# A change to a kernel

A Trainium2 kernel in raw Bass. Each change is traced through the code before it is run; then its result is given, and at the end why.

## The inputs

From the reference program:

~~~python
kernel_name = 'mk_prb_d1_jaxref_r4_1e4857'
~~~

The reference program's inputs, by name, type and shape:

~~~text
L0_attn_x: float32 [16, 512, 256]
L0_attn_Wk: float32 [256, 256]
L0_attn_bk: float32 [256]
L0_attn_Wq: float32 [256, 256]
L0_attn_bq: float32 [256]
L0_attn_Wv: float32 [256, 256]
L0_attn_bv: float32 [256]
L0_ffn_W_r: float32 [256, 256]
L0_ffn_W_k: float32 [256, 256]
L0_ffn_W_v: float32 [256, 256]
L0_ffn_mu_r: float32 [256]
L0_ffn_mu_k: float32 [256]
~~~

## The kernel

This version passes the check below.

~~~python
import concourse.bass as bass
from concourse import mybir
from contextlib import ExitStack
def attention_and_channel_mix_kernel(nc, x, Wk, bk, Wq, bq, Wv, bv, Wr, Wkf, Wvf, mu_r, mu_k, out):
    F32 = mybir.dt.float32
    F32R = mybir.dt.float32r
    ALU = mybir.AluOpType
    ACT = mybir.ActivationFunctionType
    AX = mybir.AxisListType
    B, S, D = x.shape
    P = 128
    NT = S // P
    NC = D // P
    EPS = 1e-5
    UNIT = float(D) ** -0.5
    MASKED = -1e30
    PAIR = 2 * D
    LOOP = (1, B - 2)
    PROB_AT = {3: 0, 2: 512, 0: 896, 1: 1024}
    PROB_COLS = 1280
    PROB_GROUPS = ((0, 512), (512, 1024), (1024, 1280))
    PROB_TILES = ((3,), (2, 0), (1,))
    SCORES = {3: (0, 0), 2: (1, 0), 1: (2, 0), 0: (2, 256)}
    SCORE_ORDER = (3, 2, 1, 0)
    XT_BANK = (3, 4)
    T_BANK = (5, 4)
    KEY_BANK = (5, 6)
    PROB_BANK = (7, 0, 1)
    GATE_BANK = (2, 3)
    ATTN_BANK = (4, 5)
    FFN_BANK = (6, 7)
    V_BANK = (6, 7)
    ctx = ExitStack()
    with ctx:
        def sb(name, shape, dt=F32):
            return ctx.enter_context(nc.sbuf_tensor(name, shape, dt))
        def sem(name):
            return ctx.enter_context(nc.semaphore(name))
        x_all = sb("x_all", [P, B, NT, D])
        xn = sb("xn", [P, NT, D])
        xT = sb("xT", [P, NC, S + 2])
        x_hi, x_lo = sb("x_hi", [P, NC, S], F32R), sb("x_lo", [P, NC, S], F32R)
        x_first, t_first = sb("x_first", [P, NC, P]), sb("t_first", [P, NC, P])
        diff = sb("diff", [P, NC, S])
        mixk, mixr = sb("mixk", [P, NC, S]), sb("mixr", [P, NC, S])
        mixk_hi, mixk_lo = sb("mixk_hi", [P, NC, S], F32R), sb("mixk_lo", [P, NC, S], F32R)
        mixr_hi, mixr_lo = sb("mixr_hi", [P, NC, S], F32R), sb("mixr_lo", [P, NC, S], F32R)
        t_hi, t_lo = sb("t_hi", [P, NC, S], F32R), sb("t_lo", [P, NC, S], F32R)
        v_hi, v_lo = sb("v_hi", [P, NT, D], F32R), sb("v_lo", [P, NT, D], F32R)
        probs = sb("probs", [P, PROB_COLS])
        pT_hi, pT_lo = sb("pT_hi", [P, PROB_COLS], F32R), sb("pT_lo", [P, PROB_COLS], F32R)
        relu = sb("relu", [P, NC, S])
        act = sb("act", [P, NC, S])
        act_hi, act_lo = sb("act_hi", [P, NC, S], F32R), sb("act_lo", [P, NC, S], F32R)
        gate = sb("gate", [P, NT, D])
        attn = sb("attn", [P, NT, D])
        ffn = sb("ffn", [P, NT, D])
        y = sb("y", [P, NT, D])
        stats = sb("stats", [P, NT, 6])
        mv = sb("mv", [P, NT, 2])
        var_eps, rstd = sb("var_eps", [P, NT]), sb("rstd", [P, NT])
        neg_half = sb("neg_half", [P, NT])
        neg_max, row_sum, inv_sum = sb("neg_max", [P, NT]), sb("row_sum", [P, NT]), sb("inv_sum", [P, NT])
        ident = sb("ident", [P, P])
        mask = sb("mask", [P, 3 * P])
        ident_r, mask_r = sb("ident_r", [P, P], F32R), sb("mask_r", [P, 3 * P], F32R)
        raw = {n: sb(f"raw_{n}", [P, NC, D]) for n in ("q", "k", "v")}
        raw.update({"r": ffn[:, 0:2, :], "vf": ffn[:, 2:4, :], "kf": y[:, 0:2, :]})
        QKV = {"q": 0, "k": 1, "v": 2}
        bias, shift = sb("bias", [P, 3, NC]), sb("shift", [P, 3, NC])
        row_total, neg_mean_w = sb("row_total", [P, 3, NC]), sb("neg_mean_w", [P, 3, NC])
        mu = {n: sb(f"mu_{n}", [P, NC]) for n in ("r", "k")}
        scratch = {"q": gate[:, 0:2, :], "k": gate[:, 2:4, :], "v": attn[:, 0:2, :]}
        w_hi = {n: sb(f"w_hi_{n}", [P, NC, D], F32R) for n in ("m", "v", "kf", "r", "vf")}
        w_lo = {n: sb(f"w_lo_{n}", [P, NC, D], F32R) for n in ("m", "v", "kf", "r", "vf")}
        psum = ctx.enter_context(nc.psum_tensor("psum", [P, 8, 512], F32))
        def tile_of(banks, i):
            return psum[:, banks[i // 2], (i % 2) * D:(i % 2 + 1) * D]
        def score_tile(i, cols):
            bank, at = SCORES[i]
            return psum[:, bank, at:at + cols]
        def f32(ap):
            return ap.bitcast(F32)
        x_loaded = sem("x_loaded")
        x0_loaded = [sem(f"x0_loaded_{h}") for h in range(2)]
        y_stored = sem("y_stored")
        w_loaded = {n: sem(f"w_loaded_{n}") for n in ("q", "k", "v", "kf", "r", "vf")}
        b_loaded = {n: sem(f"b_loaded_{n}") for n in ("q", "k", "v")}
        mu_loaded = sem("mu_loaded")
        consts_ready, zeroed = sem("consts_ready"), sem("zeroed")
        stats_ready, mv_ready = sem("stats_ready"), sem("mv_ready")
        var_ready, rstd_ready = sem("var_ready"), sem("rstd_ready")
        xn_ready = sem("xn_ready")
        xT_ready = sem("xT_ready")
        xT_copied, x_hi_ready, x_lo_ready = sem("xT_copied"), sem("x_hi_ready"), sem("x_lo_ready")
        diff_ready = sem("diff_ready")
        mixk_ready, mixk_hi_ready, mixk_lo_ready = sem("mixk_ready"), sem("mixk_hi_ready"), sem("mixk_lo_ready")
        mixr_ready, mixr_hi_ready, mixr_lo_ready = sem("mixr_ready"), sem("mixr_hi_ready"), sem("mixr_lo_ready")
        t_ready, t_hi_ready, t_lo_ready = sem("t_ready"), sem("t_hi_ready"), sem("t_lo_ready")
        v_ready, v_hi_ready, v_lo_ready = sem("v_ready"), sem("v_hi_ready"), sem("v_lo_ready")
        scores_ready, max_ready, exp_ready = sem("scores_ready"), sem("max_ready"), sem("exp_ready")
        pT_ready, pT_hi_ready, pT_lo_ready = sem("pT_ready"), sem("pT_hi_ready"), sem("pT_lo_ready")
        inv_ready = sem("inv_ready")
        attn_ready, attn_added = sem("attn_ready"), sem("attn_added")
        key_ready, relu_ready = sem("key_ready"), sem("relu_ready")
        act_ready, act_hi_ready, act_lo_ready = sem("act_ready"), sem("act_hi_ready"), sem("act_lo_ready")
        gate_ready, tanh_ready = sem("gate_ready"), sem("tanh_ready")
        ffn_ready, ffn_gated = sem("ffn_ready"), sem("ffn_gated")
        y_ready = sem("y_ready")
        total_ready, mean_ready, shift_ready = sem("total_ready"), sem("mean_ready"), sem("shift_ready")
        w_shifted = {n: sem(f"w_shifted_{n}") for n in ("q", "k", "v")}
        w_ready, w_hi_ready, w_lo_ready = sem("w_ready"), sem("w_hi_ready"), sem("w_lo_ready")
        W_BANK = {"kf": 0, "r": 1, "vf": 2, "m": 5, "v": 6}
        W_SCALE = {"m": 1.0, "v": 1.0, "kf": 1.0, "r": 1.0, "vf": 0.5}
        W_AT = {n: i + 1 for i, n in enumerate(W_BANK)}
        block = ctx.enter_context(nc.Block())
        x_v = x.rearrange("b (t p) d -> b p t d", p=P)
        out_v = out.rearrange("b (t p) d -> b p t d", p=P)
        @block.sync
        def _(sp):
            for h in range(2):
                sp.dma_start(x_all[:, 0, 2 * h:2 * h + 2, :], x_v[0, :, 2 * h:2 * h + 2, :]).then_inc(x0_loaded[h], 16)
            def load_w(n, w_in):
                sp.dma_start(raw[n][:, :, :], w_in.rearrange("(o p) c -> p o c", p=P)).then_inc(w_loaded[n], 16)
            load_w("kf", Wkf)
            load_w("v", Wv)
            load_w("r", Wr)
            load_w("vf", Wvf)
            sp.dma_start(x_all[:, 1, :, :], x_v[1]).then_inc(x_loaded, 16)
            def turn(b, load, halves=1):
                if load:
                    sp.wait_ge(x_loaded, 16 * b + 16)
                    sp.dma_start(x_all[:, b + 2, :, :], x_v[b + 2]).then_inc(x_loaded, 16)
                k = NT // halves
                for h in range(halves):
                    sp.wait_ge(y_ready, 2 * b + 2 - (halves - 1 - h))
                    sp.dma_start(out_v[b, :, h * k:(h + 1) * k, :], y[:, h * k:(h + 1) * k, :]).then_inc(y_stored, 16)
            turn(0, load=True)
            with sp.Fori(*LOOP) as b:
                turn(b, load=True)
            turn(B - 2, load=False)
            turn(B - 1, load=False, halves=2)
            sp.wait_ge(y_stored, 16 * (B + 1))
        @block.tensor
        def _(pe):
            def three_passes(dst, parts, end=True):
                ops = []
                for (s_hi, s_lo), (m_hi, m_lo) in parts:
                    ops += [(s_hi, m_hi), (s_hi, m_lo), (s_lo, m_hi)]
                for n, (s, m) in enumerate(ops):
                    last = nc.tensor.matmul(dst, s, m, start=(n == 0), stop=end and n == len(ops) - 1,
                                            skip_group_check=not end)
                return last
            def halves(hi, lo, c, cols):
                return hi[:, c, cols], lo[:, c, cols]
            def transpose_x(b, first=False):
                pe.wait_ge(xn_ready, 4 * b + 4)
                if not first:
                    pe.wait_ge(tanh_ready, 2 * b - 2)
                for c in range(NC):
                    for i in range(NT):
                        last = nc.tensor.transpose(psum[:, XT_BANK[c], i * P:(i + 1) * P],
                                                   xn[:, i, c * P:(c + 1) * P], ident[:, :])
                    last.then_inc(xT_ready, 1)
            def project_t(b, first=False):
                pe.wait_ge(x_lo_ready, 2 * b + 2)
                pe.wait_ge(x_hi_ready, 2 * b + 2)
                for d in range(NC):
                    if not first:
                        pe.wait_ge(attn_added, 4 * b - 2 + 2 * d)
                    three_passes(psum[:, T_BANK[d], :], [
                        (halves(w_hi["m"], w_lo["m"], c, slice(d * P, (d + 1) * P)), halves(x_hi, x_lo, c, slice(0, S)))
                        for c in range(NC)]).then_inc(t_ready, 1)
            def project_v(b, first=False):
                for i in range(NT):
                    if i % 2 == 0 and not first:
                        pe.wait_ge(ffn_gated, 2 * b - 1 + i // 2)
                    last = three_passes(tile_of(V_BANK, i), [
                        (halves(x_hi, x_lo, c, slice(i * P, (i + 1) * P)), halves(w_hi["v"], w_lo["v"], c, slice(0, D)))
                        for c in range(NC)])
                    if i % 2 == 1:
                        last.then_inc(v_ready, 1)
            def transpose_w(n):
                for c in range(NC):
                    for o in range(NC):
                        last = nc.tensor.transpose(psum[:, W_BANK[n], c * D + o * P:c * D + (o + 1) * P],
                                                   raw[n][:, o, c * P:(c + 1) * P], ident[:, :])
                last.then_inc(w_ready, 1)
            pe.wait_ge(consts_ready, 4)
            for n in ("kf", "r", "vf"):
                pe.wait_ge(w_loaded[n], 16)
                transpose_w(n)
            transpose_x(0, first=True)
            pe.wait_ge(w_shifted["q"], 2)
            pe.wait_ge(w_shifted["k"], 2)
            for c in range(NC):
                for o in range(NC):
                    last = nc.tensor.matmul(psum[:, W_BANK["m"], c * D:(c + 1) * D], raw["k"][:, o, c * P:(c + 1) * P],
                                            raw["q"][:, o, :], start=(o == 0), stop=(o == NC - 1))
            last.then_inc(w_ready, 1)
            pe.wait_ge(w_shifted["v"], 2)
            transpose_w("v")
            pe.wait_ge(w_lo_ready, W_AT["m"])
            project_t(0, first=True)
            pe.wait_ge(w_lo_ready, W_AT["v"])
            project_v(0, first=True)
            pe.wait_ge(consts_ready, 6)
            def turn(b, following):
                pe.wait_ge(t_lo_ready, 2 * b + 2)
                for i in SCORE_ORDER:
                    if i == 1:
                        pe.wait_ge(tanh_ready, 2 * b)
                    if i > 0:
                        three_passes(score_tile(i, (i + 1) * P), [
                            (halves(x_hi, x_lo, c, slice(i * P, (i + 1) * P)), halves(t_hi, t_lo, c, slice(0, (i + 1) * P)))
                            for c in range(NC)], end=False)
                    else:
                        for c in range(NC):
                            nc.tensor.matmul(score_tile(0, P), x_first[:, c, :], t_first[:, c, :], start=False, stop=False,
                                             skip_group_check=True)
                    if i != 1:
                        bank, at = SCORES[max(i, 1)]
                        at += (max(i, 1) - (i > 1)) * P
                        which = slice(0, 2 * P) if i > 1 else slice(P, 3 * P)
                        nc.tensor.matmul(psum[:, bank, at:at + 2 * P], ident_r[:, :], mask_r[:, which], start=False,
                                         stop=True, skip_group_check=True).then_inc(scores_ready, 1)
                if following:
                    transpose_x(b + 1)
                pe.wait_ge(mixk_lo_ready, b + 1)
                pe.wait_ge(v_lo_ready, 2 * b + 1)
                for o in range(NC):
                    three_passes(psum[:, KEY_BANK[o], :], [
                        (halves(w_hi["kf"], w_lo["kf"], c, slice(o * P, (o + 1) * P)), halves(mixk_hi, mixk_lo, c, slice(0, S)))
                        for c in range(NC)]).then_inc(key_ready, 1)
                pe.wait_ge(v_lo_ready, 2 * b + 2)
                for g, tiles in enumerate(PROB_TILES):
                    if g == 0:
                        pe.wait_ge(exp_ready, 4 * b + 1)
                    if g == 1:
                        pe.wait_ge(exp_ready, 4 * b + 4)
                    for i in tiles:
                        for j in range(i + 1):
                            at = PROB_AT[i] + j * P
                            last = nc.tensor.transpose(psum[:, PROB_BANK[g], at % 512:at % 512 + P],
                                                       probs[:, at:at + P], ident[:, :])
                    last.then_inc(pT_ready, 1)
                pe.wait_ge(mixr_lo_ready, b + 1)
                if following:
                    pe.wait_ge(x_hi_ready, 2 * b + 4)
                for i in range(NT):
                    last = three_passes(tile_of(GATE_BANK, i), [
                        (halves(mixr_hi, mixr_lo, c, slice(i * P, (i + 1) * P)), halves(w_hi["r"], w_lo["r"], c, slice(0, D)))
                        for c in range(NC)])
                    if i % 2 == 1:
                        last.then_inc(gate_ready, 1)
                pe.wait_ge(relu_ready, 2 * b + 2)
                for n, i in enumerate((3, 2, 0, 1)):
                    if i > 0:
                        pe.wait_ge(pT_lo_ready, 3 * b + (3, 2, 1)[i - 1])
                    last = three_passes(tile_of(ATTN_BANK, i), [
                        ((pT_hi[:, PROB_AT[i] + j * P:PROB_AT[i] + (j + 1) * P], pT_lo[:, PROB_AT[i] + j * P:PROB_AT[i] + (j + 1) * P]),
                         (v_hi[:, j, :], v_lo[:, j, :])) for j in range(i + 1)])
                    if n % 2 == 1:
                        last.then_inc(attn_ready, 1)
                pe.wait_ge(act_lo_ready, 2 * b + 2)
                for i in range(NT):
                    last = three_passes(tile_of(FFN_BANK, i), [
                        (halves(act_hi, act_lo, c, slice(i * P, (i + 1) * P)), halves(w_hi["vf"], w_lo["vf"], c, slice(0, D)))
                        for c in range(NC)])
                    if i % 2 == 1:
                        last.then_inc(ffn_ready, 1)
                if following:
                    project_t(b + 1)
                    project_v(b + 1)
            turn(0, True)
            with pe.Fori(*LOOP) as b:
                turn(b, True)
            turn(B - 2, True)
            turn(B - 1, False)
        @block.scalar
        def _(sc):
            for n, w_in in (("q", Wq), ("k", Wk)):
                sc.dma_start(raw[n][:, :, :], w_in.rearrange("(o p) c -> p o c", p=P)).then_inc(w_loaded[n], 16)
            sc.preload_act_table(ACT.Exp)
            for n in ("q", "k", "v"):
                sc.wait_ge(w_loaded[n], 16)
                for o in range(NC):
                    nc.scalar.activation(scratch[n][:, o, :], raw[n][:, o, :], ACT.Copy,
                                         accum_out=row_total[:, QKV[n], o:o + 1]).then_inc(total_ready, 1)
            def copy_x(b):
                sc.wait_ge(mixr_ready, b)
                for c in range(NC):
                    sc.wait_ge(xT_ready, 2 * b + c + 1)
                    nc.scalar.activation(xT[:, c, 1:S + 1], psum[:, XT_BANK[c], :], ACT.Copy).then_inc(xT_copied, 1)
                    nc.scalar.activation(x_first[:, c, :], psum[:, XT_BANK[c], 0:P], ACT.Copy, bias=UNIT)
                    nc.scalar.activation(x_hi[:, c, :], psum[:, XT_BANK[c], :], ACT.Copy, bias=UNIT).then_inc(x_hi_ready, 1)
            def upper_mix(b, src, dst, src_ready, dst_ready, read):
                sc.wait_ge(src_ready, b + 1)
                sc.wait_ge(read, 2 * b)
                nc.scalar.activation(dst[:, :, :], src[:, :, :], ACT.Copy).then_inc(dst_ready, 1)
            def upper_t(b):
                for d in range(NC):
                    sc.wait_ge(t_ready, 2 * b + d + 1)
                    nc.scalar.activation(t_first[:, d, :], psum[:, T_BANK[d], 0:P], ACT.Copy)
                    nc.scalar.activation(t_hi[:, d, :], psum[:, T_BANK[d], :], ACT.Copy).then_inc(t_hi_ready, 1)
            def upper_v(b):
                for h in range(2):
                    sc.wait_ge(v_ready, 2 * b + h + 1)
                    nc.scalar.activation(v_hi[:, 2 * h:2 * h + 2, :], psum[:, V_BANK[h], :].rearrange("p (t d) -> p t d", d=D),
                                         ACT.Copy).then_inc(v_hi_ready, 1)
            def upper_w(n):
                sc.wait_ge(w_ready, W_AT[n])
                nc.scalar.activation(w_hi[n][:, :, :], psum[:, W_BANK[n], :].rearrange("p (c o) -> p c o", o=D),
                                     ACT.Copy, scale=W_SCALE[n]).then_inc(w_hi_ready, 1)
            upper_w("kf")
            upper_w("r")
            upper_w("vf")
            copy_x(0)
            upper_w("m")
            upper_w("v")
            upper_t(0)
            upper_v(0)
            upper_mix(0, mixk, mixk_hi, mixk_ready, mixk_hi_ready, key_ready)
            upper_mix(0, mixr, mixr_hi, mixr_ready, mixr_hi_ready, gate_ready)
            def turn(b, following):
                for n, i in enumerate(SCORE_ORDER):
                    sc.wait_ge(max_ready, 3 * b + min(n, 2) + 1)
                    nc.scalar.activation(probs[:, PROB_AT[i]:PROB_AT[i] + (i + 1) * P], score_tile(i, (i + 1) * P), ACT.Exp,
                                         bias=neg_max[:, i:i + 1], accum_out=row_sum[:, i:i + 1]).then_inc(exp_ready, 1)
                if following:
                    copy_x(b + 1)
                sc.wait_ge(act_ready, 2 * b)
                for o in range(NC):
                    sc.wait_ge(key_ready, 2 * b + o + 1)
                    nc.scalar.activation(relu[:, o, :], psum[:, KEY_BANK[o], :], ACT.Relu).then_inc(relu_ready, 1)
                for g, (lo, hi) in enumerate(PROB_GROUPS):
                    sc.wait_ge(pT_ready, 3 * b + g + 1)
                    nc.scalar.activation(pT_hi[:, lo:hi], psum[:, PROB_BANK[g], 0:hi - lo], ACT.Copy).then_inc(pT_hi_ready, 1)
                for o in range(NC):
                    sc.wait_ge(act_ready, 2 * b + o + 1)
                    nc.scalar.activation(act_hi[:, o, :], act[:, o, :], ACT.Copy).then_inc(act_hi_ready, 1)
                sc.wait_ge(ffn_gated, 2 * b)
                for h in range(2):
                    sc.wait_ge(gate_ready, 2 * b + h + 1)
                    nc.scalar.activation(gate[:, 2 * h:2 * h + 2, :], psum[:, GATE_BANK[h], :].rearrange("p (t d) -> p t d", d=D),
                                         ACT.Tanh, scale=0.5).then_inc(tanh_ready, 1)
                if following:
                    upper_mix(b + 1, mixk, mixk_hi, mixk_ready, mixk_hi_ready, key_ready)
                    upper_mix(b + 1, mixr, mixr_hi, mixr_ready, mixr_hi_ready, gate_ready)
                    upper_t(b + 1)
                    upper_v(b + 1)
            turn(0, True)
            with sc.Fori(*LOOP) as b:
                turn(b, True)
            turn(B - 2, True)
            turn(B - 1, False)
        @block.vector
        def _(dv):
            def statistics(b, loaded):
                for t in range(NT):
                    loaded(t)
                    nc.vector.bn_stats(stats[:, t, :], x_all[:, b, t, :]).then_inc(stats_ready, 1)
            def aggregate(b):
                for t in range(NT):
                    nc.vector.bn_aggr(mv[:, t, :], stats[:, t, :]).then_inc(mv_ready, 1)
                dv.wait_ge(mv_ready, 4 * b + 4)
                nc.vector.tensor_scalar(var_eps[:, :], mv[:, :, 1], EPS, None, ALU.add).then_inc(var_ready, 1)
            def normalise(b):
                dv.wait_ge(rstd_ready, b + 1)
                dv.wait_ge(xT_ready, 2 * b)
                for t in range(NT):
                    nc.vector.tensor_scalar(xn[:, t, :], x_all[:, b, t, :], mv[:, t, 0:1], rstd[:, t:t + 1],
                                            ALU.subtract, ALU.mult).then_inc(xn_ready, 1)
            def difference(b):
                dv.wait_ge(xT_copied, 2 * b + 2)
                nc.vector.tensor_tensor(diff[:, :, :], xT[:, :, 1:S + 1], xT[:, :, 0:S], ALU.subtract).then_inc(diff_ready, 1)
            def lower_x(b):
                for c in range(NC):
                    dv.wait_ge(x_hi_ready, 2 * b + c + 1)
                    nc.vector.scalar_tensor_tensor(out=x_lo[:, c, :], in0=xT[:, c, 1:S + 1], scalar=UNIT, in1=f32(x_hi[:, c, :]),
                                                   op0=ALU.add, op1=ALU.subtract).then_inc(x_lo_ready, 1)
            def mix(b, m, dst, ready, lo_ready):
                dv.wait_ge(diff_ready, b + 1)
                dv.wait_ge(lo_ready, b)
                for c in range(NC):
                    last = nc.vector.scalar_tensor_tensor(out=dst[:, c, :], in0=diff[:, c, :], scalar=mu[m][:, c:c + 1],
                                                          in1=xT[:, c, 0:S], op0=ALU.mult, op1=ALU.add)
                last.then_inc(ready, 1)
            def lower_t(b):
                for d in range(NC):
                    dv.wait_ge(t_hi_ready, 2 * b + d + 1)
                    nc.vector.tensor_tensor(t_lo[:, d, :], psum[:, T_BANK[d], :], f32(t_hi[:, d, :]),
                                            ALU.subtract).then_inc(t_lo_ready, 1)
            def lower_v(b):
                for h in range(2):
                    dv.wait_ge(v_hi_ready, 2 * b + h + 1)
                    nc.vector.tensor_tensor(v_lo[:, 2 * h:2 * h + 2, :], psum[:, V_BANK[h], :].rearrange("p (t d) -> p t d", d=D),
                                            f32(v_hi[:, 2 * h:2 * h + 2, :]), ALU.subtract).then_inc(v_lo_ready, 1)
            def lower_w(n):
                dv.wait_ge(w_hi_ready, W_AT[n])
                nc.vector.scalar_tensor_tensor(out=w_lo[n][:, :, :], in0=psum[:, W_BANK[n], :].rearrange("p (c o) -> p c o", o=D),
                                               scalar=W_SCALE[n], in1=f32(w_hi[n][:, :, :]), op0=ALU.mult,
                                               op1=ALU.subtract).then_inc(w_lo_ready, 1)
            def prepare(names, at):
                these = slice(QKV[names[0]], QKV[names[-1]] + 1)
                dv.wait_ge(total_ready, NC * (QKV[names[-1]] + 1))
                nc.vector.tensor_scalar(neg_mean_w[:, these, :], row_total[:, these, :], -1.0 / D, None, ALU.mult).then_inc(mean_ready, 1)
                for n in names:
                    dv.wait_ge(b_loaded[n], 16)
                dv.wait_ge(mean_ready, at)
                nc.vector.scalar_tensor_tensor(out=shift[:, these, :], in0=bias[:, these, :], scalar=UNIT,
                                               in1=neg_mean_w[:, these, :], op0=ALU.mult, op1=ALU.add).then_inc(shift_ready, 1)
                dv.wait_ge(shift_ready, at)
                for n in names:
                    for o in range(NC):
                        nc.vector.tensor_scalar(raw[n][:, o, :], raw[n][:, o, :], shift[:, QKV[n], o:o + 1],
                                                UNIT if n == "q" else 1.0, ALU.add, ALU.mult).then_inc(w_shifted[n], 1)
            statistics(0, lambda t: dv.wait_ge(x0_loaded[t // 2], 16))
            dv.wait_ge(stats_ready, 4)
            aggregate(0)
            prepare(("q", "k"), 1)
            normalise(0)
            prepare(("v",), 2)
            statistics(1, lambda t: dv.wait_ge(x_loaded, 16))
            dv.wait_ge(stats_ready, 8)
            aggregate(1)
            dv.wait_ge(consts_ready, 4)
            nc.vector.tensor_copy(ident_r[:, :], ident[:, :]).then_inc(consts_ready, 1)
            nc.vector.tensor_copy(mask_r[:, :], mask[:, :]).then_inc(consts_ready, 1)
            lower_w("kf")
            lower_w("r")
            lower_w("vf")
            lower_x(0)
            lower_w("m")
            lower_w("v")
            difference(0)
            lower_t(0)
            dv.wait_ge(mu_loaded, 32)
            mix(0, "k", mixk, mixk_ready, mixk_lo_ready)
            normalise(1)
            lower_v(0)
            mix(0, "r", mixr, mixr_ready, mixr_lo_ready)
            def turn(b, following, after_next):
                for n, i in enumerate(SCORE_ORDER):
                    if i > 0:
                        dv.wait_ge(scores_ready, 3 * b + n + 1)
                    last = nc.vector.tensor_reduce(neg_max[:, i:i + 1], score_tile(i, (i + 1) * P), AX.X, ALU.max,
                                                   negate=True)
                    if i != 1:
                        last.then_inc(max_ready, 1)
                if after_next:
                    statistics(b + 2, lambda t: dv.wait_ge(x_loaded, 16 * b + 32) if t == 0 else None)
                if following:
                    difference(b + 1)
                for g, (lo, hi) in enumerate(PROB_GROUPS):
                    dv.wait_ge(pT_hi_ready, 3 * b + g + 1)
                    nc.vector.tensor_tensor(pT_lo[:, lo:hi], psum[:, PROB_BANK[g], 0:hi - lo], f32(pT_hi[:, lo:hi]),
                                            ALU.subtract).then_inc(pT_lo_ready, 1)
                if after_next:
                    dv.wait_ge(stats_ready, 4 * b + 12)
                if following:
                    lower_x(b + 1)
                if after_next:
                    aggregate(b + 2)
                if following:
                    mix(b + 1, "k", mixk, mixk_ready, mixk_lo_ready)
                    mix(b + 1, "r", mixr, mixr_ready, mixr_lo_ready)
                dv.wait_ge(exp_ready, 4 * b + 4)
                nc.vector.reciprocal(inv_sum[:, :], row_sum[:, :]).then_inc(inv_ready, 1)
                dv.wait_ge(inv_ready, b + 1)
                for n, i in enumerate((3, 2, 0, 1)):
                    dv.wait_ge(attn_ready, 2 * b + n // 2 + 1)
                    nc.vector.scalar_tensor_tensor(out=attn[:, i, :], in0=tile_of(ATTN_BANK, i), scalar=inv_sum[:, i:i + 1],
                                                   in1=x_all[:, b, i, :], op0=ALU.mult, op1=ALU.add).then_inc(attn_added, 1)
                dv.wait_ge(tanh_ready, 2 * b + 2)
                dv.wait_ge(attn_added, 4 * b + 4)
                dv.wait_ge(y_stored, 16 * b)
                for h in range(2):
                    two = slice(2 * h, 2 * h + 2)
                    dv.wait_ge(ffn_ready, 2 * b + h + 1)
                    nc.vector.scalar_tensor_tensor(out=ffn[:, two, :], in0=gate[:, two, :], scalar=1.0,
                                                   in1=psum[:, FFN_BANK[h], :].rearrange("p (t d) -> p t d", d=D),
                                                   op0=ALU.add, op1=ALU.mult).then_inc(ffn_gated, 1)
                    dv.wait_ge(ffn_gated, 2 * b + h + 1)
                    nc.vector.tensor_tensor(y[:, two, :], attn[:, two, :], ffn[:, two, :], ALU.add).then_inc(y_ready, 1)
                if following:
                    lower_t(b + 1)
                if after_next:
                    normalise(b + 2)
                if following:
                    lower_v(b + 1)
            turn(0, True, True)
            with dv.Fori(*LOOP) as b:
                turn(b, True, True)
            turn(B - 2, True, False)
            turn(B - 1, False, False)
        @block.gpsimd
        def _(gp):
            gp.memset(neg_half[:, :], -0.5).then_inc(consts_ready, 1)
            gp.memset(xT[:, :, 0:1], 0.0).then_inc(consts_ready, 1)
            for tile in (ident, mask):
                gp.memset(tile[:, :], 0.0).then_inc(zeroed, 1)
            def load_bias(n, b_in):
                gp.dma_start(bias[:, QKV[n], :], b_in.rearrange("(o p) -> p o", p=P),
                             allow_slow_non_contiguous=True).then_inc(b_loaded[n], 16)
            load_bias("q", bq)
            load_bias("k", bk)
            gp.wait_ge(zeroed, 2)
            gp.affine_select(out=ident[:, :], in_=ident[:, :], compare_op=ALU.not_equal, fill=1.0, base=0,
                             pattern=[[-1, P]], channel_multiplier=1).then_inc(consts_ready, 1)
            causal = mask[:, P:3 * P].rearrange("p (a k) -> p a k", k=P)
            gp.affine_select(out=causal, in_=causal, compare_op=ALU.is_ge, fill=MASKED, base=0,
                             pattern=[[0, 2], [-1, P]], channel_multiplier=1).then_inc(consts_ready, 1)
            def inverse_deviation(b):
                gp.wait_ge(var_ready, b + 1)
                nc.gpsimd.tensor_tensor(rstd[:, :], var_eps[:, :], neg_half[:, :], ALU.pow).then_inc(rstd_ready, 1)
            def lower(b, whole, hi, lo, hi_ready, lo_ready):
                gp.wait_ge(hi_ready, b + 1)
                nc.gpsimd.tensor_tensor(lo[:, :, :], whole[:, :, :], f32(hi[:, :, :]), ALU.subtract).then_inc(lo_ready, 1)
            load_bias("v", bv)
            inverse_deviation(0)
            for n, m_in in (("k", mu_k), ("r", mu_r)):
                gp.dma_start(mu[n][:, :], m_in.rearrange("(c p) -> p c", p=P), allow_slow_non_contiguous=True).then_inc(mu_loaded, 16)
            inverse_deviation(1)
            lower(0, mixk, mixk_hi, mixk_lo, mixk_hi_ready, mixk_lo_ready)
            lower(0, mixr, mixr_hi, mixr_lo, mixr_hi_ready, mixr_lo_ready)
            def turn(b, following, after_next):
                for o in range(NC):
                    gp.wait_ge(relu_ready, 2 * b + o + 1)
                    if o == 0:
                        gp.wait_ge(act_hi_ready, 2 * b)
                        gp.wait_ge(act_lo_ready, 2 * b)
                    nc.gpsimd.tensor_tensor(act[:, o, :], relu[:, o, :], relu[:, o, :], ALU.mult).then_inc(act_ready, 1)
                for o in range(NC):
                    gp.wait_ge(act_hi_ready, 2 * b + o + 1)
                    nc.gpsimd.tensor_tensor(act_lo[:, o, :], act[:, o, :], f32(act_hi[:, o, :]),
                                            ALU.subtract).then_inc(act_lo_ready, 1)
                if following:
                    lower(b + 1, mixk, mixk_hi, mixk_lo, mixk_hi_ready, mixk_lo_ready)
                if after_next:
                    inverse_deviation(b + 2)
                if following:
                    lower(b + 1, mixr, mixr_hi, mixr_lo, mixr_hi_ready, mixr_lo_ready)
            turn(0, True, True)
            with gp.Fori(*LOOP) as b:
                turn(b, True, True)
            turn(B - 2, True, False)
            turn(B - 1, False, False)
_INS = ["L0_attn_x", "L0_attn_Wk", "L0_attn_bk", "L0_attn_Wq", "L0_attn_bq", "L0_attn_Wv", "L0_attn_bv",
        "L0_ffn_W_r", "L0_ffn_W_k", "L0_ffn_W_v", "L0_ffn_mu_r", "L0_ffn_mu_k"]
def kernel(**inputs):
    import numpy as _np
    import concourse.bacc as _bacc
    from concourse import mybir as _mybir
    from concourse.bass_utils import run_bass_kernel_spmd as _run
    nc = _bacc.Bacc("TRN2", target_bir_lowering=False, num_devices=1)
    arrays, args = {}, []
    for name in _INS:
        a = _np.ascontiguousarray(inputs[name])
        arrays[f"in_{name}"] = a
        args.append(nc.dram_tensor(f"in_{name}", a.shape, _mybir.dt.from_np(a.dtype), kind="ExternalInput").ap())
    out = nc.dram_tensor("out_0", inputs["L0_attn_x"].shape, _mybir.dt.float32, kind="ExternalOutput").ap()
    attention_and_channel_mix_kernel(nc, *args, out)
    r = _run(nc, [arrays], core_ids=[0])
    return r.results[0]["out_0"]
~~~

## The check

Each version is built for the chip and then run in the instruction-level simulator with its race detector on. The run must end, and the outputs must be finite and agree with the reference within bounds. A version can fail by a data race, a semaphore race, a deadlock, NaN or inf, wrong values, a read of memory that it has not written, or a refusal by the build. The simulator fills memory that was never written with NaN and refuses most reads of bytes that still belong to an earlier tile. The race detector takes semaphore waits and drains, with what follows from them, as order. Queue order serves between TensorE's matmuls and transposes, except in the row-tile case below; on another engine it does not order a compute instruction's write after an earlier compute instruction's read, whatever the distance. It also counts as data races, when nothing orders them, two engines on one PSUM bank and 32-partition quadrant, reads included; two matmuls from different row tiles of one tiling mode into one bank and quadrant; and two Pool instructions in which different Q7 cores both read or both write the same 16 partitions, the cores being counted from each operand's start partition. A wait on an engine's compute instruction covers its earlier compute instructions. Most reads of SBUF or PSUM bytes last written under another tensor's name are refused, padding included.

## Change 1, to the kernel above

~~~diff
--- before.py
+++ after.py
@@ -15,6 +15,7 @@
     UNIT = float(D) ** -0.5
     MASKED = -1e30
     PAIR = 2 * D
+    WARM_UP = 10
     LOOP = (1, B - 2)
     PROB_AT = {3: 0, 2: 512, 0: 896, 1: 1024}
     PROB_COLS = 1280
@@ -110,7 +111,7 @@
         total_ready, mean_ready, shift_ready = sem("total_ready"), sem("mean_ready"), sem("shift_ready")
         w_shifted = {n: sem(f"w_shifted_{n}") for n in ("q", "k", "v")}
         w_ready, w_hi_ready, w_lo_ready = sem("w_ready"), sem("w_hi_ready"), sem("w_lo_ready")
-        W_BANK = {"kf": 0, "r": 1, "vf": 2, "m": 5, "v": 6}
+        W_BANK = {"kf": 0, "m": 5, "v": 6, "r": 1, "vf": 2}
         W_SCALE = {"m": 1.0, "v": 1.0, "kf": 1.0, "r": 1.0, "vf": 0.5}
         W_AT = {n: i + 1 for i, n in enumerate(W_BANK)}
         block = ctx.enter_context(nc.Block())
@@ -168,6 +169,8 @@
                 for d in range(NC):
                     if not first:
                         pe.wait_ge(attn_added, 4 * b - 2 + 2 * d)
+                    elif d == 1:
+                        pe.wait_ge(xT_copied, NC)
                     three_passes(psum[:, T_BANK[d], :], [
                         (halves(w_hi["m"], w_lo["m"], c, slice(d * P, (d + 1) * P)), halves(x_hi, x_lo, c, slice(0, S)))
                         for c in range(NC)]).then_inc(t_ready, 1)
@@ -186,11 +189,12 @@
                         last = nc.tensor.transpose(psum[:, W_BANK[n], c * D + o * P:c * D + (o + 1) * P],
                                                    raw[n][:, o, c * P:(c + 1) * P], ident[:, :])
                 last.then_inc(w_ready, 1)
+            pe.wait_ge(zeroed, 1)
+            for _ in range(WARM_UP):
+                nc.tensor.matmul(psum[:, 7, 0:2 * P], probs[:, 0:P], probs[:, 0:2 * P], start=True, stop=True)
             pe.wait_ge(consts_ready, 4)
-            for n in ("kf", "r", "vf"):
-                pe.wait_ge(w_loaded[n], 16)
-                transpose_w(n)
-            transpose_x(0, first=True)
+            pe.wait_ge(w_loaded["kf"], 16)
+            transpose_w("kf")
             pe.wait_ge(w_shifted["q"], 2)
             pe.wait_ge(w_shifted["k"], 2)
             for c in range(NC):
@@ -198,13 +202,18 @@
                     last = nc.tensor.matmul(psum[:, W_BANK["m"], c * D:(c + 1) * D], raw["k"][:, o, c * P:(c + 1) * P],
                                             raw["q"][:, o, :], start=(o == 0), stop=(o == NC - 1))
             last.then_inc(w_ready, 1)
+            transpose_x(0, first=True)
             pe.wait_ge(w_shifted["v"], 2)
             transpose_w("v")
+            for n in ("r", "vf"):
+                pe.wait_ge(w_loaded[n], 16)
+                transpose_w(n)
             pe.wait_ge(w_lo_ready, W_AT["m"])
             project_t(0, first=True)
             pe.wait_ge(w_lo_ready, W_AT["v"])
             project_v(0, first=True)
             pe.wait_ge(consts_ready, 6)
+            pe.wait_ge(w_lo_ready, W_AT["vf"])
             def turn(b, following):
                 pe.wait_ge(t_lo_ready, 2 * b + 2)
                 for i in SCORE_ORDER:
@@ -287,13 +296,17 @@
                 for o in range(NC):
                     nc.scalar.activation(scratch[n][:, o, :], raw[n][:, o, :], ACT.Copy,
                                          accum_out=row_total[:, QKV[n], o:o + 1]).then_inc(total_ready, 1)
+            def whole_x(c):
+                nc.scalar.activation(x_first[:, c, :], psum[:, XT_BANK[c], 0:P], ACT.Copy, bias=UNIT)
+                nc.scalar.activation(xT[:, c, 1:S + 1], psum[:, XT_BANK[c], :], ACT.Copy).then_inc(xT_copied, 1)
+            def upper_x(c):
+                nc.scalar.activation(x_hi[:, c, :], psum[:, XT_BANK[c], :], ACT.Copy, bias=UNIT).then_inc(x_hi_ready, 1)
             def copy_x(b):
                 sc.wait_ge(mixr_ready, b)
                 for c in range(NC):
                     sc.wait_ge(xT_ready, 2 * b + c + 1)
-                    nc.scalar.activation(xT[:, c, 1:S + 1], psum[:, XT_BANK[c], :], ACT.Copy).then_inc(xT_copied, 1)
-                    nc.scalar.activation(x_first[:, c, :], psum[:, XT_BANK[c], 0:P], ACT.Copy, bias=UNIT)
-                    nc.scalar.activation(x_hi[:, c, :], psum[:, XT_BANK[c], :], ACT.Copy, bias=UNIT).then_inc(x_hi_ready, 1)
+                    whole_x(c)
+                    upper_x(c)
             def upper_mix(b, src, dst, src_ready, dst_ready, read):
                 sc.wait_ge(src_ready, b + 1)
                 sc.wait_ge(read, 2 * b)
@@ -313,12 +326,16 @@
                 nc.scalar.activation(w_hi[n][:, :, :], psum[:, W_BANK[n], :].rearrange("p (c o) -> p c o", o=D),
                                      ACT.Copy, scale=W_SCALE[n]).then_inc(w_hi_ready, 1)
             upper_w("kf")
+            upper_w("m")
+            for c in range(NC):
+                sc.wait_ge(xT_ready, c + 1)
+                upper_x(c)
+            for c in range(NC):
+                whole_x(c)
+            upper_w("v")
+            upper_t(0)
             upper_w("r")
             upper_w("vf")
-            copy_x(0)
-            upper_w("m")
-            upper_w("v")
-            upper_t(0)
             upper_v(0)
             upper_mix(0, mixk, mixk_hi, mixk_ready, mixk_hi_ready, key_ready)
             upper_mix(0, mixr, mixr_hi, mixr_ready, mixr_hi_ready, gate_ready)
@@ -374,10 +391,10 @@
             def difference(b):
                 dv.wait_ge(xT_copied, 2 * b + 2)
                 nc.vector.tensor_tensor(diff[:, :, :], xT[:, :, 1:S + 1], xT[:, :, 0:S], ALU.subtract).then_inc(diff_ready, 1)
-            def lower_x(b):
+            def lower_x(b, whole):
                 for c in range(NC):
                     dv.wait_ge(x_hi_ready, 2 * b + c + 1)
-                    nc.vector.scalar_tensor_tensor(out=x_lo[:, c, :], in0=xT[:, c, 1:S + 1], scalar=UNIT, in1=f32(x_hi[:, c, :]),
+                    nc.vector.scalar_tensor_tensor(out=x_lo[:, c, :], in0=whole(c), scalar=UNIT, in1=f32(x_hi[:, c, :]),
                                                    op0=ALU.add, op1=ALU.subtract).then_inc(x_lo_ready, 1)
             def mix(b, m, dst, ready, lo_ready):
                 dv.wait_ge(diff_ready, b + 1)
@@ -421,24 +438,24 @@
             prepare(("q", "k"), 1)
             normalise(0)
             prepare(("v",), 2)
+            lower_w("kf")
+            dv.wait_ge(consts_ready, 4)
+            nc.vector.tensor_copy(ident_r[:, :], ident[:, :]).then_inc(consts_ready, 1)
+            lower_w("m")
+            lower_x(0, lambda c: psum[:, XT_BANK[c], :])
+            nc.vector.tensor_copy(mask_r[:, :], mask[:, :]).then_inc(consts_ready, 1)
             statistics(1, lambda t: dv.wait_ge(x_loaded, 16))
+            lower_w("v")
+            difference(0)
             dv.wait_ge(stats_ready, 8)
             aggregate(1)
-            dv.wait_ge(consts_ready, 4)
-            nc.vector.tensor_copy(ident_r[:, :], ident[:, :]).then_inc(consts_ready, 1)
-            nc.vector.tensor_copy(mask_r[:, :], mask[:, :]).then_inc(consts_ready, 1)
-            lower_w("kf")
+            dv.wait_ge(mu_loaded, 32)
+            mix(0, "k", mixk, mixk_ready, mixk_lo_ready)
+            lower_t(0)
             lower_w("r")
             lower_w("vf")
-            lower_x(0)
-            lower_w("m")
-            lower_w("v")
-            difference(0)
-            lower_t(0)
-            dv.wait_ge(mu_loaded, 32)
-            mix(0, "k", mixk, mixk_ready, mixk_lo_ready)
+            lower_v(0)
             normalise(1)
-            lower_v(0)
             mix(0, "r", mixr, mixr_ready, mixr_lo_ready)
             def turn(b, following, after_next):
                 for n, i in enumerate(SCORE_ORDER):
@@ -459,7 +476,7 @@
                 if after_next:
                     dv.wait_ge(stats_ready, 4 * b + 12)
                 if following:
-                    lower_x(b + 1)
+                    lower_x(b + 1, lambda c: xT[:, c, 1:S + 1])
                 if after_next:
                     aggregate(b + 2)
                 if following:
@@ -496,16 +513,17 @@
             turn(B - 1, False, False)
         @block.gpsimd
         def _(gp):
-            gp.memset(neg_half[:, :], -0.5).then_inc(consts_ready, 1)
-            gp.memset(xT[:, :, 0:1], 0.0).then_inc(consts_ready, 1)
-            for tile in (ident, mask):
-                gp.memset(tile[:, :], 0.0).then_inc(zeroed, 1)
             def load_bias(n, b_in):
                 gp.dma_start(bias[:, QKV[n], :], b_in.rearrange("(o p) -> p o", p=P),
                              allow_slow_non_contiguous=True).then_inc(b_loaded[n], 16)
+            gp.memset(probs[:, 0:2 * P], 0.0).then_inc(zeroed, 1)
             load_bias("q", bq)
             load_bias("k", bk)
-            gp.wait_ge(zeroed, 2)
+            for tile in (ident, mask):
+                gp.memset(tile[:, :], 0.0).then_inc(zeroed, 1)
+            gp.memset(neg_half[:, :], -0.5).then_inc(consts_ready, 1)
+            gp.memset(xT[:, :, 0:1], 0.0).then_inc(consts_ready, 1)
+            gp.wait_ge(zeroed, 3)
             gp.affine_select(out=ident[:, :], in_=ident[:, :], compare_op=ALU.not_equal, fill=1.0, base=0,
                              pattern=[[-1, P]], channel_multiplier=1).then_inc(consts_ready, 1)
             causal = mask[:, P:3 * P].rearrange("p (a k) -> p a k", k=P)
~~~

### Trace

1. Hunks in order:
   - `WARM_UP = 10` is added.
   - `W_BANK` is reordered, so `W_AT` becomes kf 1, m 2, v 3, r 4, vf 5.
   - `project_t` gains a first-trip wait on `xT_copied` before d=1 (bank 4).
   - The TensorE prologue gains ten matmuls into bank 7 from `probs`, a wait `zeroed` >= 1, the order kf, m, x, v, r, vf, and a final wait `w_lo_ready` >= 5.
   - `copy_x` is split into `whole_x` and `upper_x`. The ScalarE prologue becomes kf, m, both `upper_x`, both `whole_x`, v, t, r, vf, v-upper.
   - `lower_x` takes a source. The prologue passes `psum[:, XT_BANK[c], :]` (banks 3, 4) and the turns pass `xT`.
   - The VectorE prologue is reordered.
   - GpSimd zeroes `probs` first, moves the `neg_half` and `xT` memsets after `ident` and `mask`, and waits `zeroed` >= 3.

2. Weight counts. TensorE increments `w_ready` in the order kf, m, v, r, vf. ScalarE runs `upper_w` in that order, and VectorE runs `lower_w` in that order. The values 1 to 5 therefore mean the same weight on all three engines. This closes by `W_AT = {n: i + 1 for i, n in enumerate(W_BANK)}`.

3. Warm-up. Is `probs[:, 0:2 * P]` written before the matmuls read it? `gp.memset(probs[:, 0:2 * P], 0.0).then_inc(zeroed, 1)` is GpSimd's first instruction and the first increment of `zeroed`, and TensorE waits for 1. Columns 0 to 255 are covered. Both operands are fp32, the output is 256 columns of bank 7, within one bank. The later `Exp` writes to `probs` follow `max_ready`, which follows `scores_ready` from TensorE after the warm-up, so those writes are ordered. Bank 7's next writer is `project_v` on TensorE (V_BANK[1]).

4. Could the prologue deadlock?
   - TensorE's m product needs `w_shifted` q and k; VectorE gives these before any `lower_w`.
   - `transpose_x(0)` needs `normalise(0)`, also earlier on VectorE.
   - VectorE's `lower_w("kf")` needs ScalarE's `upper_w("kf")`, which follows only the totals.
   - `project_t(0)` needs `x_lo_ready` 2, `xT_copied` 2 and `w_lo_ready` 2. VectorE reaches `lower_x(0, ...)` after `lower_w("m")`, and ScalarE reaches `whole_x` with no wait beyond `xT_ready`.
   - `project_v(0)` needs `w_lo_ready` 3, and VectorE's `lower_w("v")` comes before `lower_t(0)`.
   - ScalarE's `upper_w("r")` follows `upper_t(0)`, and TensorE transposed r before `project_t(0)`.
   
   No cycle is found.

5. Does `project_t(0)` overwrite a bank still being read? d=0 writes bank 5, which held m; `w_lo_ready` >= 2 covers VectorE's read, and that read followed ScalarE's through `w_hi_ready`. d=1 writes bank 4, which holds the transposed x. `x_hi_ready` 2, `x_lo_ready` 2 and `xT_copied` 2 cover all its readers; `x_first` is copied before the increment inside `whole_x`. The overwrite is ordered.

6. Now the readers of banks 3 and 4 against each other. ScalarE issues, in order:
   - wait `xT_ready` 1, `upper_x(0)` reads bank 3, `x_hi_ready` becomes 1;
   - wait `xT_ready` 2, `upper_x(1)` reads bank 4, `x_hi_ready` becomes 2;
   - `whole_x(0)` reads bank 3 twice (`x_first`, then `xT`);
   - `whole_x(1)` reads bank 4 twice.

   VectorE issues `dv.wait_ge(x_hi_ready, 1)`, then reads `psum[:, 3, :]` across all 128 partitions; then it waits for 2 and reads bank 4.

   Is VectorE's read of bank 3 ordered with `whole_x(0)`? VectorE's wait covers only `upper_x(0)`. It would need `xT_copied` >= 1 to follow `whole_x(0)`, but its first wait on `xT_copied` is in `difference(0)`, after `lower_x`. In the other direction, ScalarE would need `x_lo_ready` before `whole_x(0)`; it has no such wait there. Nor does `lower_w("m")` help: it waits `w_hi_ready` 2, which ScalarE raised before any `upper_x`.

   So `whole_x(0)` and `lower_x` c=0 are unordered on bank 3 in all four quadrants. The same holds for `whole_x(1)` and `lower_x` c=1 on bank 4, where VectorE starts on the very increment after which ScalarE goes on.

7. Does it matter that both only read? The Trainium skill states for PSUM that ScalarE-read with VectorE-read on one bank and quadrant raises `PSUM_COLLISION`, even at disjoint columns, and colliding readers mostly get wrong data. The check likewise counts two engines on one bank and quadrant, reads included. In the version before, `lower_x(0)` read `xT` in SBUF, so this pair did not exist. Later turns still use `xT[:, c, 1:S + 1]`, so the fault lies in the prologue only.

8. GpSimd reorder. `neg_half` is read by `inverse_deviation(0)`. Before, its memset preceded the `zeroed` memsets, so the wait on `zeroed` covered it. Now the memset of `neg_half` follows those of `ident` and `mask`, and `gp.wait_ge(zeroed, 3)` covers only `probs`, `ident`, `mask`. The next wait, `var_ready` 1, comes from VectorE before its `consts_ready` wait. The write and read use the same partitions, so the same Q7 cores in program order; only queue order links them. Whether the detector accepts that read-after-write at this distance is unsettled here. If it does not, the result is again a data race.

9. The zero column of `xT`, now also outside the `zeroed` wait, is read in `difference(0)`, after `dv.wait_ge(consts_ready, 4)`, which all four GpSimd increments must meet. That place closes.

10. Remaining banks at the first turn: scores go to 0, 1, 2, which held kf, r, vf. `pe.wait_ge(w_lo_ready, W_AT["vf"])` covers all five. `ident_r` and `mask_r` keep the wait `consts_ready` >= 6.

11. Weighing. The bank 3 and bank 4 read pairs lack any ordering edge on every schedule, and they occur in the prologue before any output. The `neg_half` read is a possible earlier report of the same class. The arithmetic, counts and waits otherwise hold, so no deadlock or wrong count competes. The forecast is a data race, as a PSUM bank conflict between ScalarE's `whole_x` and VectorE's `lower_x`.

Verdict before the run: it fails with a data race (chance of passing: 4 in 100).

### Result

The version failed with a data race.

~~~text
RaceCondition: Single-core race (core 0)
READ(neg_half) without proper synchronization with prior op WRITE(neg_half) which is Pool instruction #10, but this READ is only synchronized with Pool instructions through #9.
Prior Instruction I-1656 :  PL Memset out=[dt.float32@neg_half_set:[[4, 128], [1, 4]]] mode=Const constant=3204448256  update:S[consts_ready]++1
Current Instruction I-1667 :  PL TensorTensor wait:S[var_ready]>=1 out=[dt.float32@rstd_set:[[4, 128], [1, 4]]] in=[dt.float32@var_eps_set:[[4, 128], [1, 4]], dt.float32@neg_half_set:[[4, 128], [1, 4]]] op=AluOpType.pow  update:S[rstd_ready]++1
~~~

## Trying a fix

Step 8 found it: Pool instruction #10 is the `neg_half` memset, and waits cover only through #9. A repair must put it ahead of the increments counted by `gp.wait_ge(zeroed, 3)`. Step 6's unordered PSUM reads also need an edge: `x_lo_ready` before `whole_x`.

~~~diff
--- before.py
+++ after.py
@@ -332,4 +332,5 @@
                 upper_x(c)
             for c in range(NC):
+                sc.wait_ge(x_lo_ready, c + 1)
                 whole_x(c)
             upper_w("v")
@@ -520,7 +521,7 @@
             load_bias("q", bq)
             load_bias("k", bk)
+            gp.memset(neg_half[:, :], -0.5).then_inc(consts_ready, 1)
             for tile in (ident, mask):
                 gp.memset(tile[:, :], 0.0).then_inc(zeroed, 1)
-            gp.memset(neg_half[:, :], -0.5).then_inc(consts_ready, 1)
             gp.memset(xT[:, :, 0:1], 0.0).then_inc(consts_ready, 1)
             gp.wait_ge(zeroed, 3)
~~~

The `neg_half` memset now precedes the last `zeroed` increment, so the existing wait covers it. Each `whole_x(c)` now follows VectorE's read of the same bank. The new wait closes no cycle: VectorE needs only `w_hi_ready` 2 and `x_hi_ready`, both raised earlier on ScalarE, and no wait on `xT_copied` precedes `lower_x`. Increment counts are unchanged. What remains is a hidden fault elsewhere in the reordered prologue, which a recount of banks and tiles did not show. Chance of passing: 88 in 100.

The patched version passed the check.

The run confirms that both edges satisfy the check; no run tested either hunk alone, and the patched version was not run on a chip. The patch orders both pairs, so `whole_x(c)` can no longer overlap VectorE's read of the same bank. The forecast's "VectorE needs only `w_hi_ready` 2 and `x_hi_ready`" is false: the path to `lower_x` also waits for `total_ready` 6, `consts_ready` 4 and others, all met without `whole_x`. Its "must put it ahead of the increments" is too strict: the patch leaves the memset behind the `probs` increment, and a Pool wait on `consts_ready` that covers the memset would order that pair as well. For the PSUM reads, a wait on `xT_copied` before each `lower_x` read would also be an edge. Neither alternative was run.

## Why change 1 failed

The deciding rule is the check's: semaphore waits and drains give order, a wait on an engine's compute instruction covers its earlier compute instructions, and queue order on Pool does not serve. Before the change the `neg_half` memset came ahead of both `zeroed` memsets, so `gp.wait_ge(zeroed, 2)` covered it.

On a chip this pair is likely harmless: `neg_half`, `var_eps` and `rstd` all start at partition 0, so each Q7 core reads what it wrote itself, and the Trainium skill names stale bytes for partitions that a different core wrote. That one core's write is visible to its own next read is not settled here; not run.

The trace in hindsight. The forecast of a data race was right, but the trace ranked another pair first; the reported cause was named second, in step 8, and left "unsettled here". The message settles it. Step 4 leaves out waits of ScalarE: `upper_w("kf")` does not follow "only the totals", and the way to `whole_x` has waits beyond `xT_ready`, since the copies of kf and m wait for `w_ready` 1 and 2. TensorE raises both without needing either `whole_x` or `lower_w`, so no cycle follows.

Steps 6 and 7, which carried the verdict, describe a second fault, on banks 3 and 4. The run of the change stopped before showing it, and no run tested it alone. The patched version orders that pair through `x_lo_ready` and passed, which agrees with the trace but does not prove that the check would have reported it.

Step 9 holds: the four increments are those of `neg_half`, `xT`, `ident` and `causal`, and VectorE's two come after the wait.

To carry over. When an engine's writes are reordered, recount which of them precede the increments that a later wait counts; a tile moved behind them needs another wait or a drain that covers its write before it is read. When a read moves from an SBUF copy to the PSUM bank, look for another engine's accesses to that bank and quadrant, reads included, that nothing orders with it.
